# A change to a kernel

A Trainium2 kernel in raw Bass. Each change is traced through the code before it is run; then its result is given, and at the end why.

## The inputs

From the reference program:

~~~python
kernel_name = 'mk_adj_resnorm_d4_adj_r2_2f38fe'
~~~

The reference program's inputs, by name, type and shape:

~~~text
x: float32 [4096, 128]
adj: float32 [4096, 4096]
L0_gnn_W_msg: float32 [128, 128]
L0_gnn_b_msg: float32 [128]
L0_gnn_W_ih: float32 [384, 128]
L0_gnn_W_hh: float32 [384, 128]
L0_gnn_b_ih: float32 [384]
L0_gnn_b_hh: float32 [384]
L1_gnn_weight: float32 [128, 128]
L1_gnn_bias: float32 [128]
L2_gnn_Wq: float32 [128, 128]
L2_gnn_bq: float32 [128]
L2_gnn_Wk: float32 [128, 128]
L2_gnn_bk: float32 [128]
L2_gnn_Wv: float32 [128, 128]
L2_gnn_bv: float32 [128]
L2_gnn_Ws: float32 [128, 128]
L2_gnn_bs: float32 [128]
L2_gnn_Wb: float32 [384, 1]
L3_gnn_weight: float32 [128, 128]
L3_gnn_bias: float32 [128]
~~~

## The kernel

This version passes the check below. Parts that the changes do not touch are left out, as marked.

~~~python
from contextlib import ExitStack
import concourse.bass as bass
from concourse import mybir
F32 = mybir.dt.float32
F32R = mybir.dt.float32r
BF16 = mybir.dt.bfloat16
ALU = mybir.AluOpType
ACT = mybir.ActivationFunctionType
AX = mybir.AxisListType
P = 128
N = 4096
CONSTS = 6
WEIGHTS = 19
TILES = N // P
CHUNK = 512
CHUNKS = N // CHUNK
TPC = CHUNK // P
SLOTS = 8
JPS = TILES // SLOTS
H, C = 4, 32
BLOCK = 1024
BLOCKS = N // BLOCK
COLS = TPC * BLOCKS
UPB = BLOCK // P
SCORE_SCALE = 1.0 / float(C) ** 0.5
MASKED = -1.0e30
LOWEST = -1.0e20
LN_EPS = 1e-5
# ... lines 29 to 43 stand in the diff
    i = n * H + u // 2 + lead
    if i < COLS * H:
        return c, i // H, i % H
    return None if last_chunk else (c + 1, i // H - COLS, i % H)
class Steps:
    def __init__(self, *names):
        self.names = names
    def __call__(self, c, name):
        return c * len(self.names) + self.names.index(name) + 1
# ... lines 53 to 67 left out
    def bank(self, use):
        return self.BANKS[self.uses.index(use) % len(self.BANKS)]
# ... lines 70 to 81 left out
TURN_BANKS = TurnBanks()
# ... lines 83 to 85 left out
def build_program(nc, adj_cols, adj, x_tiles, x_t, w_msg, b_msg, w_ih, w_hh, b_ih, b_hh, w_gcn, b_gcn,
# ... lines 87 to 93 left out
    with ExitStack() as ctx:
        def sb(name, shape, dt=F32):
            return ctx.enter_context(nc.sbuf_tensor(name, shape, dt))
        def sem(name):
            return ctx.enter_context(nc.semaphore(name))
        k4 = sb("k4", [P, H, N], F32R)
        parts = sb("parts", [P, 2, CHUNK], F32R)
        stat_x = sb("stat_x", [P, TILES, P])
# ... lines 102 to 114 stand in the diff
        small = sb("small", [P, 340])
        taken = [0]
# ... lines 117 to 122 left out
        minus_half, half, minus_one = cut(4), cut(4), cut(4)
        dinv = cut(TILES)
        deg = cut(4)
        deg_on = cut(4)
        bn6 = cut(24)
        mean_var = cut(8).rearrange("p (t k) -> p t k", k=2)
        rstd = cut(4)
# ... lines 130 to 132 left out
        blocksum = cut(32).rearrange("p (b k) -> p b k", b=2)
        rowmax, rowsum, noedge, rrow = cut(4), cut(4), cut(4), cut(4)
        mix = cut(16)
        mix2 = cut(16)
        zz, ez, beta = cut(4), cut(4), cut(4)
        xx, mm, mh, hh = cut(4), cut(4), cut(4), cut(4)
        s1, s2, s3, s4, s5, s6, s7 = [cut(4) for _ in range(7)]
        t1, t2, t3 = [cut(4) for _ in range(3)]
        RING = SLOTS * JPS * CHUNK
# ... lines 142 to 144 left out
        colsum = arena[:, RING + 10 * CHUNK:RING + 12 * CHUNK]
# ... lines 146 to 150 left out
        cols = arena[:, 0:4 * H * BLOCK].rearrange("p (s h n) -> p s h n", s=4, h=H)
        at = 4 * H * BLOCK
        turned = arena[:, at:at + 4 * CHUNK].rearrange("p (s n) -> p s n", s=4)
# ... lines 154 to 160 stand in the diff
        x3_t = wide
        bank = ctx.enter_context(nc.psum_tensor("bank", [P, 8, CHUNK], F32))
        def tiles(ap):
            return ap.rearrange("p (t f) -> p t f", f=P)
        def per_tile(row, n=TPC):
            return row.unsqueeze(1).to_broadcast([P, n, P])
        x_in = sem("x_in")
        weights_in = sem("weights_in")
        consts_set = sem("consts_set")
        bias_dve = sem("bias_dve")
        bias_act = sem("bias_act")
# ... lines 172 to 176 left out
        gru_pe, gru_act, gru_dve, gru_pool = [sem(f"gru_{e}") for e in ("pe", "act", "dve", "pool")]
        gru_xt_in, gru_x1_out = sem("gru_xt_in"), sem("gru_x1_out")
        GP = Steps("degree", "msg", "r", "z", "n_in", "n_hid", "y_turned", "x1_turned", "support")
        GA = Steps("agg", "msg", "r", "z", "n", "x1_t")
        GV = Steps("degree", "deg_on", "hn", "rhn", "npre", "diff", "zdiff", "nz", "y", "bn6", "bn", "x1", "dinv", "scaled")
# ... lines 182 to 189 left out
        adj_landed = [sem(f"adj_landed{s}") for s in range(2)]
        q4_landed = [sem(f"q4_landed{s}") for s in range(2)]
        bias_ready = sem("bias_ready")
        scores_ready = sem("scores_ready")
        masked_ready = sem("masked_ready")
        shift_ready = sem("shift_ready")
        exp_ready = sem("exp_ready")
        unit_turned = sem("unit_turned")
# ... lines 198 to 217 stand in the diff
        HA = Steps("agg", "uu", "tanh", "ln_a", "ln_b", "w", "ww", "tanh2")
        HV = Steps("y", "bn6", "bn", "out")
        HG = Steps("un", "un_max", "p", "un_inv", "fac", "wn", "wn_max", "p2", "wn_inv", "f2", "fh", "eps", "rstd")
        block = ctx.enter_context(nc.Block())
        @block.sync
        def _(sp):
            def load_ring(layer, c, first):
                for s in range(SLOTS):
                    turn = layer * CHUNKS + c
                    if not first:
                        sp.wait_ge(ring_multiplied, (turn - 1) * SLOTS + s + 1)
# ... lines 229 to 247 left out
            def load_queries(c, t, fresh):
                if not (fresh and t < 2):
                    sp.wait_ge(scores_ready, (c * TPC + t - 1) * BLOCKS * H)
                for g in range(4):
                    sp.dma_start(parts[g * C:(g + 1) * C, t % 2, :].bitcast(F32).rearrange("p (h n) -> p h n", h=H),
                                 q4_dram[bass.ds(c, 1), g, :, :, t * P:(t + 1) * P].rearrange("o h c n -> (o c) h n")
                                 ).then_inc(q4_landed[t % 2], 16)
            def attention_loads(c, first):
                for m in range(COLS):
# ... lines 257 to 269 stand in the diff
            def store_x3(c):
                sp.wait_ge(att_dve, AV(c, "x3"))
                sp.dma_start(x3_dram[:, bass.ds(c * CHUNK, CHUNK)], x3_g).then_inc(att_x3_out, 16)
            sp.wait_ge(ring_multiplied, 2 * CHUNKS * SLOTS)
            sp.wait_ge(gcn_dve, CV(CHUNKS - 1, "root"))
            sp.wait_ge(gcn_q_out, 64 * CHUNKS)
            sp.wait_ge(gcn_k4_in, 64 * CHUNKS)
            sp.wait_ge(gcn_root_out, 16 * CHUNKS)
            sp.wait_ge(gcn_x2_out, 16 * CHUNKS)
            attention_loads(0, True)
            load_residuals(0)
            for m in range(COLS):
# ... lines 282 to 288 stand in the diff
            load_residuals(CHUNKS - 1)
            sp.wait_ge(unit_turned, CHUNKS * COLS * UPB)
# ... lines 291 to 294 left out
            sp.wait_ge(hyp_out, 16 * CHUNKS)
        @block.tensor
        def _(pe):
# ... lines 298 to 301 left out
            def product(layer, c, hooks):
                stat = stat_x if layer == 0 else stat_s
                for s in range(SLOTS):
# ... lines 305 to 310 left out
                    for hook in hooks.get(s, ()):
                        hook()
            def degree(c):
                pe.wait_ge(ring_summed, (c + 1) * SLOTS)
                for t in range(TPC):
                    for half_ in range(2):
                        last = pe.matmul(bank[:, 1, t:t + 1], colsum[:, half_ * CHUNK + t * P:half_ * CHUNK + (t + 1) * P],
                                         ones, start=(half_ == 0), stop=(half_ == 1))
                last.then_inc(gru_pe, 1)
            def message(c):
                pe.wait_ge(gru_act, GA(c, "agg"))
                pe.matmul(bank[:, 2, :], wmsg, agg_t, start=True, stop=True).then_inc(gru_pe, 1)
            def gates(c):
                pe.wait_ge(gru_act, GA(c, "msg"))
                pe.wait_ge(gru_xt_in, 16 * (c + 1))
                for g in range(2):
                    pe.matmul(bank[:, 3 + g, :], wih[:, g * P:(g + 1) * P], msg_t, start=True, stop=False)
                    pe.matmul(bank[:, 3 + g, :], whh[:, g * P:(g + 1) * P], xt_in, start=False,
                              stop=True).then_inc(gru_pe, 1)
                pe.matmul(bank[:, 5, :], wih[:, 2 * P:3 * P], msg_t, start=True, stop=True).then_inc(gru_pe, 1)
                pe.matmul(bank[:, 6, :], whh[:, 2 * P:3 * P], xt_in, start=True, stop=True).then_inc(gru_pe, 1)
            def turn_y(c):
                pe.wait_ge(gru_dve, GV(c, "y"))
                turn4(7, y_t).then_inc(gru_pe, 1)
            def turn_x1(c):
                pe.wait_ge(gru_dve, GV(c, "x1"))
                turn4(7, x_new).then_inc(gru_pe, 1)
            def support(c):
                pe.wait_ge(gru_act, GA(c, "x1_t"))
                pe.wait_ge(gru_dve, GV(c, "degree"))
                for t in range(TPC):
# ... lines 342 to 350 stand in the diff
            def turn_x2(c):
                pe.wait_ge(gcn_dve, CV(c, "x2"))
                turn4(1, x_new).then_inc(gcn_pe, 1)
            def project(c):
                pe.wait_ge(gcn_act, CA(c, "x2_t"))
                pe.matmul(bank[:, 3, :], wk[:, :], x_new_t, start=True, stop=True).then_inc(gcn_pe, 1)
                pe.matmul(bank[:, 4, :], wq[:, :], x_new_t, start=True, stop=True).then_inc(gcn_pe, 1)
                for t in range(TPC):
                    last = pe.matmul(bank[:, 5 + t // 2, (t % 2) * 256:(t % 2) * 256 + 256],
# ... lines 360 to 366 stand in the diff
                        hook()
            pe.wait_ge(x_in, 16)
# ... lines 369 to 371 left out
            with pe.Fori(1, CHUNKS) as c:
                pe.wait_ge(gru_act, GA(c - 1, "agg"))
# ... lines 374 to 380 stand in the diff
                pe.wait_ge(gcn_act, CA(c - 1, "agg"))
                product(1, c, gcn_hooks(c - 1))
            run(gcn_hooks(CHUNKS - 1))
            def scores(c, m, h, fresh):
# ... lines 385 to 387 left out
                if not (fresh and m == 0 and h < 2):
                    pe.wait_ge(masked_ready, (c * COLS + m) * H + h - 1)
# ... lines 390 to 406 left out
                    pe.wait_ge(tile_dve, TV((c - chunks) * TPC + prev[1] // BLOCKS - 1, "wide"))
                else:
                    pe.wait_ge(att_act, AA(c - chunks - 1, {"x3": "x3_t", "mx": "mx"}[prev[0]]))
            def turn_unit(c, n, u, first):
# ... lines 411 to 413 left out
                b_ = TURN_BANKS.bank(("unit", n, u))
# ... lines 415 to 449 left out
            def attention(c, first, last_chunk):
                for n in range(COLS):
                    for u in range(UPB):
                        ahead = head_ahead(c, n, u, SCORE_LEAD, last_chunk)
# ... lines 454 to 477 left out
            attention(CHUNKS - 1, False, True)
            def turn_u(c):
# ... lines 480 to 491 stand in the diff
            turn_u(last)
        @block.scalar
        def _(act):
            for ap, src in ((wmsg, w_msg), (wih, w_ih), (whh, w_hh), (bmsg, b_msg), (bih, b_ih), (bhh, b_hh),
                            (bq, b_q), (bk, b_k), (wgcn[:, :], w_gcn), (wq[:, :], w_q), (wk[:, :], w_k),
                            (wvs[:, :], w_vs), (whyp[:, :], w_hyp)):
                act.dma_start(ap, src).then_inc(weights_in, 16)
            for ap, src in ((bgcn[:, :], b_gcn), (bvs[:, :], b_vs), (hbias[:, :], b_hyp), (wbo[:, :], w_beta[0:P]),
                            (wbr[:, :], w_beta[P:2 * P]), (wb3, w_beta[2 * P:3 * P])):
                act.dma_start(ap, src.partition_broadcast(P)).then_inc(weights_in, 16)
# ... lines 502 to 578 left out
            def block_weights(c, t):
                g = c * TPC + t
                act.wait_ge(tile_dve, TV(g, "below"))
                act.activation(mix, mix, ACT.Exp, scale=SCORE_SCALE).then_inc(tile_act, 1)
# ... lines 583 to 588 left out
            def post_steps(c, x3_bank, mx_bank, wide_free):
                def beta_exp():
                    act.wait_ge(att_dve, AV(c, "zz"))
                    act.activation(ez, zz, ACT.Exp, scale=-1.0).then_inc(att_act, 1)
                def copy_x3():
                    act.wait_ge(att_pe, AP_(c, "x3_turned"))
                    act.wait_ge(tile_dve, TV(wide_free, "out"))
                    act.activation(x3_t, bank[:, x3_bank, :], ACT.Copy).then_inc(att_act, 1)
                def copy_mx():
                    act.wait_ge(att_pe, AP_(c, "mx"))
                    act.activation(mx_g, bank[:, mx_bank, :], ACT.Copy).then_inc(att_act, 1)
                def logs(name):
                    act.wait_ge(att_pool, AG(c, name))
                    act.activation(t1, s3, ACT.Ln, bias=1.0, scale=1.0).then_inc(att_act, 1)
                    act.activation(t2, s3, ACT.Ln, bias=1.0, scale=-1.0).then_inc(att_act, 1)
# ... lines 604 to 620 stand in the diff
                            elif not first:
                                copy_out(c - 1, TPC - 1)
                        if u not in VECTOR_UNITS:
                            copy_unit(c, n, u, first)
                        ahead = head_ahead(c, n, u, EXP_LEAD, last_chunk)
                        if u % 2 == 1 and ahead:
                            exponent(*ahead)
                        if (n, u) in post:
                            post[(n, u)]()
            for i in range(EXP_LEAD):
                exponent(0, i // H, i % H)
            attention(0, True, False)
# ... lines 633 to 644 stand in the diff
                else:
                    act.wait_ge(hyp_dve, HV(c - 1, "y"))
                act.dma_start(res_in, x3_dram[:, bass.ds(c * CHUNK, CHUNK)]).then_inc(hyp_in, 16)
                act.wait_ge(ring_multiplied, (2 * CHUNKS + c + 1) * SLOTS)
# ... lines 649 to 660 left out
                for t in range(TPC):
                    last = act.activation(msg_t[:, t * P:(t + 1) * P], bank[:, 1, t * P:(t + 1) * P], ACT.Relu,
                                          scale=s5[:, t:t + 1])
# ... lines 664 to 670 left out
                act.activation(t1, s7, ACT.Tanh).then_inc(hyp_act, 1)
                act.wait_ge(hyp_dve, HV(c, "out"))
                act.dma_start(out[:, bass.ds(c * CHUNK, CHUNK)], x_new).then_inc(hyp_out, 16)
            hyperbolic(0, True)
            with act.Fori(1, CHUNKS) as c:
# ... lines 676 to 690 stand in the diff
                                             mean_var[:, t, 0:1], rstd[:, t:t + 1], ALU.subtract, ALU.mult)
                return last
            dve.wait_ge(weights_in, 16 * WEIGHTS)
            dve.tensor_tensor(wbo[:, :], wbo[:, :], wb3, ALU.add).then_inc(bias_dve, 1)
            dve.tensor_tensor(wbr[:, :], wbr[:, :], wb3, ALU.subtract).then_inc(bias_dve, 1)
            dve.tensor_tensor(brz, bih[:, 0:2], bhh[:, 0:2], ALU.add).then_inc(bias_dve, 1)
# ... lines 697 to 703 left out
            def sum_slot(c, s, fresh):
# ... lines 705 to 707 left out
                if s == 0:
                    if not fresh:
                        dve.wait_ge(gru_pe, GP(c - 1, "degree"))
                    dve.tensor_tensor(colsum, lo, hi, ALU.add).then_inc(ring_summed, 1)
                else:
                    dve.wait_ge(ring_summed, c * SLOTS + s)
                    dve.tensor_tensor(colsum, colsum, lo, ALU.add).then_inc(half_summed, 1)
                    dve.wait_ge(half_summed, c * (SLOTS - 1) + s)
                    dve.tensor_tensor(colsum, colsum, hi, ALU.add).then_inc(ring_summed, 1)
            def gru_steps(c):
                def degree():
                    dve.wait_ge(gru_pe, GP(c, "degree"))
                    dve.tensor_scalar(deg, bank[:, 1, 0:4], 1.0, None, ALU.add).then_inc(gru_dve, 1)
                    dve.wait_ge(gru_dve, GV(c, "degree"))
                    dve.tensor_scalar(deg_on, deg, 0.0, None, ALU.is_gt).then_inc(gru_dve, 1)
                def gate():
                    dve.wait_ge(gru_pe, GP(c, "n_hid"))
                    dve.tensor_scalar(hn_t, bank[:, 6, :], bhh[:, 2:3], 0.5, ALU.add, ALU.mult).then_inc(gru_dve, 1)
                    dve.wait_ge(gru_dve, GV(c, "hn"))
                    dve.wait_ge(gru_act, GA(c, "r"))
                    dve.scalar_tensor_tensor(hn_t, r_t, 1.0, hn_t, ALU.add, ALU.mult).then_inc(gru_dve, 1)
                    dve.wait_ge(gru_dve, GV(c, "rhn"))
                    dve.tensor_tensor(hn_t, bank[:, 5, :], hn_t, ALU.add).then_inc(gru_dve, 1)
                def blend():
                    dve.wait_ge(gru_act, GA(c, "n"))
                    dve.tensor_tensor(y_t, xt_in, n_t, ALU.subtract).then_inc(gru_dve, 1)
                    dve.wait_ge(gru_dve, GV(c, "diff"))
                    dve.scalar_tensor_tensor(y_t, z_t, 1.0, y_t, ALU.add, ALU.mult).then_inc(gru_dve, 1)
                    dve.wait_ge(gru_dve, GV(c, "zdiff"))
                    dve.scalar_tensor_tensor(y_t, y_t, 0.5, n_t, ALU.mult, ALU.add).then_inc(gru_dve, 1)
                    dve.wait_ge(gru_dve, GV(c, "nz"))
                    dve.tensor_tensor(y_t, y_t, xt_in, ALU.add).then_inc(gru_dve, 1)
                def stats():
                    dve.wait_ge(gru_pe, GP(c, "y_turned"))
                    norm_stats(bank[:, 7, :], gru_dve, GV, c)
                def norm():
                    dve.wait_ge(gru_pool, GG(c, "rstd"))
                    normalise(x_new, bank[:, 7, :]).then_inc(gru_dve, 1)
                def scale():
                    dve.wait_ge(gru_pool, GG(c, "deg_pow"))
                    dcol = dinv[:, bass.ds(c * TPC, TPC)]
                    dve.tensor_tensor(dcol, deg, deg_on, ALU.mult).then_inc(gru_dve, 1)
                    dve.wait_ge(gru_dve, GV(c, "dinv"))
# ... lines 751 to 757 stand in the diff
                    for step in steps.get(s, ()):
                        step()
# ... lines 760 to 766 left out
            def gcn(c):
# ... lines 768 to 773 left out
                for t in range(TPC):
                    s_ = slice(t * P, (t + 1) * P)
# ... lines 776 to 800 left out
            def mask(c, m, h, first):
                t, b = m // BLOCKS, m % BLOCKS
                if h == 0:
                    dve.wait_ge(bias_ready, c * COLS + m + 1)
                    if not (first and m < 4):
                        dve.wait_ge(unit_turned, (c * COLS + m - 3) * UPB)
                dve.wait_ge(scores_ready, (c * COLS + m) * H + h + 1)
                dve.nop(nofuse=True)
# ... lines 809 to 815 stand in the diff
                    dve.tensor_scalar(shift[:, t % 2, b * H:(b + 1) * H], blockmax[:, t % 2, b * H:(b + 1) * H],
                                      -SCORE_SCALE, None, ALU.mult).then_inc(shift_ready, 1)
            def copy_unit(c, n, u, first):
                k = n * UPB + u
                dve.wait_ge(unit_turned, c * COLS * UPB + k + 1)
                if not (first and k < 4):
                    dve.wait_ge(unit_used, c * COLS * UPB + k - 3)
                dve.tensor_copy(turned[:, k % 4, :], bank[:, TURN_BANKS.bank(("unit", n, u)), :]).then_inc(unit_copied_dve, 1)
            def below_max(c, t):
                g = c * TPC + t
                bm = blockmax[:, t % 2, :].rearrange("p (b h) -> p b h", h=H)
                dve.wait_ge(masked_ready, (g + 1) * BLOCKS * H)
                dve.tensor_reduce(rowmax, bm.rearrange("p b h -> p h b"), AX.X, ALU.max).then_inc(tile_dve, 1)
# ... lines 829 to 876 stand in the diff
                def norm_x3():
                    dve.wait_ge(att_pool, AG(c, "x3sq"))
                    dve.tensor_reduce(xx, tiles(y_g), AX.X, ALU.add).then_inc(att_dve, 1)
# ... lines 880 to 908 stand in the diff
                    for u in range(UPB):
                        ahead = head_ahead(c, n, u, MASK_LEAD, last_chunk)
                        if u % 2 == 0 and ahead:
# ... lines 912 to 927 stand in the diff
                mask(0, i // H, i % H, True)
            attention(0, True, False)
# ... lines 930 to 940 stand in the diff
                dve.wait_ge(hyp_dve, HV(c, "y"))
                norm_stats(y_n, hyp_dve, HV, c)
                dve.wait_ge(hyp_pool, HG(c, "rstd"))
# ... lines 944 to 950 left out
        def _(pool):
# ... lines 952 to 965 left out
            def stage(sem_, st):
                def step(c, name, ins):
                    ins.then_inc(sem_, 1)
                    pool.wait_ge(sem_, st(c, name))
                    pool.nop(nofuse=True)
                return step
            def rsqrt_var(c, step):
                pool.nop(nofuse=True)
                step(c, "eps", pool.tensor_scalar(rstd, mean_var[:, :, 1], LN_EPS, None, ALU.add))
                step(c, "rstd", pool.tensor_tensor(rstd, rstd, minus_half, ALU.pow))
# ... lines 976 to 986 left out
            def gcn(c):
# ... lines 988 to 990 left out
                pool.wait_ge(gcn_dve, CV(c, "bn"))
                rsqrt_var(c, step)
                pool.wait_ge(gcn_k_out, 64 * (c + 1))
                for g in range(4):
                    pool.dma_start(k4[g * C:(g + 1) * C, :, bass.ds(c * CHUNK, CHUNK)].bitcast(F32),
                                   k4_dram[bass.ds(c, 1), g, :, :, :].rearrange("o h c n -> (o c) h n")
                                   ).then_inc(gcn_k4_in, 16)
            gcn(0)
            with pool.Fori(1, CHUNKS) as c:
# ... lines 1000 to 1009 stand in the diff
                def tt(name, out_, a, b, op):
                    step(c, name, pool.tensor_tensor(out_, a, b, op))
# ... lines 1012 to 1016 left out
                def beta_terms():
                    pool.wait_ge(tile_dve, TV(c * TPC + TPC - 1, "out"))
                    pool.wait_ge(att_in, 32 * (c + 1))
# ... lines 1020 to 1027 stand in the diff
                def x3sq():
                    pool.wait_ge(att_dve, AV(c, "x3"))
                    tt("x3sq", y_g, x3_g, x3_g, ALU.mult)
                def mx_terms():
                    pool.wait_ge(att_act, AA(c, "mx"))
                    pool.wait_ge(att_dve, AV(c, "xx"))
                    tt("mxsq", y_g, mx_g, mx_g, ALU.mult)
                    tt("mxhb", tiles(root_g), tiles(mx_g), per_tile(hbias[:, :]), ALU.mult)
                def norms():
                    pool.wait_ge(att_dve, AV(c, "mh"))
# ... lines 1038 to 1042 left out
                def argument():
# ... lines 1044 to 1049 left out
                def coefficients():
# ... lines 1051 to 1062 left out
                    tt("den_inv", s3, s7, minus_one, ALU.pow)
                    ts("a_num", s6, s6, hb[:, 3:4], ALU.add)
                    tt("a_g", s6, s6, s4, ALU.mult)
# ... lines 1066 to 1073 stand in the diff
                    tt("hn", s1, hh, half, ALU.pow)
                    ts("hn_max", s1, s1, MIN_NORM, ALU.max)
                    ts("pn", s3, s1, MAX_NORM, ALU.min)
                def factor():
                    pool.wait_ge(att_act, AA(c, "ln_d"))
                    tt("fa", t1, t1, t2, ALU.subtract)
# ... lines 1080 to 1087 stand in the diff
                post = post_steps(c - 1) if not first else {}
                for n in range(COLS):
                    for half_ in range(2):
                        if half_ == 1:
                            ahead = n + BIAS_LEAD
                            if ahead < COLS:
# ... lines 1094 to 1101 stand in the diff
            with pool.Fori(1, CHUNKS - 1) as c:
                attention(c, False, False)
# ... lines 1104 to 1111 stand in the diff
                step(c, "un", pool.tensor_tensor(s2, s1, half, ALU.pow))
                step(c, "un_max", pool.tensor_scalar(s2, s2, MIN_NORM, None, ALU.max))
# ... lines 1114 to 1123 left out
                step(c, "fac", pool.tensor_tensor(s5, s5, t2, ALU.mult))
# ... lines 1125 to 1172 left out
~~~

## The check

Each version is built for the chip and then run in the instruction-level simulator with its race detector on. The run must end, and the outputs must be finite and agree with the reference within bounds. A version can fail by a data race, a semaphore race, a deadlock, NaN or inf, wrong values, a read of memory that it has not written, or a refusal by the build. The simulator fills memory that was never written with NaN and refuses most reads of bytes that still belong to an earlier tile.

## Change 1, to the kernel above

~~~diff
--- before.py
+++ after.py
@@ -29,15 +29,15 @@
 MIN_NORM = 1e-15
 MAX_NORM = 1.0 - 0.004
 ARTANH_MAX = 1.0 - 1e-7
-VECTOR_UNITS = (1, 4, 6)
+VECTOR_UNITS = (0, 2, 4, 6)
 SCORE_LEAD = 11
 MASK_LEAD = 10
 EXP_LEAD = 6
-BIAS_LEAD = 4
+BIAS_LEAD = 6
 USE_LAG = 3
 OUT_AT = 5
-X3_AT = (5, 3)
-MX_AT = (6, 3)
+X3_AT = (6, 5)
+MX_AT = (7, 5)
 def is_zero(c):
     return isinstance(c, int) and c == 0
 def head_ahead(c, n, u, lead, last_chunk):
@@ -102,13 +102,10 @@
         stat_s = sb("stat_s", [P, TILES, P])
         arena = sb("arena", [P, 25600])
         ident = sb("ident", [P, P])
-        wgcn = sb("wgcn", [P, P])
-        wq = sb("wq", [P, P])
-        wk = sb("wk", [P, P])
-        wvs = sb("wvs", [P, 2 * P])
+        early = sb("early", [P, 8 * P])
+        wgcn, wq, wk, bgcn = [early[:, i * P:(i + 1) * P] for i in range(4)]
+        wvs, bvs = early[:, 4 * P:6 * P], early[:, 6 * P:8 * P]
         whyp = sb("whyp", [P, P])
-        bgcn = sb("bgcn", [P, P])
-        bvs = sb("bvs", [P, 2 * P])
         wbo = sb("wbo", [P, P])
         wbr = sb("wbr", [P, P])
         hbias = sb("hbias", [P, P])
@@ -154,7 +151,8 @@
         at += 4 * CHUNK
         adj_in = arena[:, at:at + 2 * BLOCK].rearrange("p (s n) -> p s n", s=2)
         at += 2 * BLOCK
-        maskbias = arena[:, at:at + BLOCK].bitcast(BF16).rearrange("p (s n) -> p s n", s=2)
+        maskbias = [half_[:, i * BLOCK:(i + 1) * BLOCK] for half_ in
+                    (arena[:, at:at + BLOCK].bitcast(BF16), early[:, :].bitcast(BF16)) for i in range(2)]
         at += BLOCK
         o_t, wide, o_n, root_g, x2_g, y_g, x3_g, mx_g = [arena[:, at + i * CHUNK:at + (i + 1) * CHUNK]
                                                         for i in range(8)]
@@ -198,20 +196,21 @@
         unit_copied_act = sem("unit_copied_act")
         unit_copied_dve = sem("unit_copied_dve")
         unit_used = sem("unit_used")
-        tile_pe, tile_act, tile_dve = sem("tile_pe"), sem("tile_act"), sem("tile_dve")
+        tile_pe, tile_act, tile_dve, tile_pool = [sem(f"tile_{e}") for e in ("pe", "act", "dve", "pool")]
         TP = Steps("turned")
         TA = Steps("weights", "copied")
-        TV = Steps("rowmax", "below", "wsum", "rowsum", "noedge", "guard", "recip", "mix", "wide", "out")
+        TV = Steps("rowmax", "below", "wide", "out")
+        TG = Steps("wsum", "pair", "rowsum", "noedge", "guard", "recip", "mix")
         att_pe, att_act, att_dve, att_pool = [sem(f"att_{e}") for e in ("pe", "act", "dve", "pool")]
         att_in, att_x3_out = sem("att_in"), sem("att_x3_out")
         AP_ = Steps("x3_turned", "mx")
         AA = Steps("ez", "x3_t", "mx", "ln_a", "ln_b", "tanh", "ln_c", "ln_d")
-        AV = Steps("zz", "one_ez", "beta", "y", "bn6", "bn", "x3", "xx", "mm", "mh", "scaled_bias", "h", "hh", "xt")
-        AG = Steps("zo", "zr", "z", "diff", "sum", "eps", "rstd", "x3sq", "mxsq", "mxhb",
+        AV = Steps("zz", "one_ez", "beta", "bn6", "bn", "x3", "xx", "mm", "mh", "hh")
+        AG = Steps("zo", "zr", "z", "diff", "sum", "root_b", "y", "eps", "rstd", "x3sq", "mxsq", "mxhb",
                    "xn", "xn_max", "mn", "mn_max", "xn_min", "a", "a_half", "xn_inv", "arg", "arg2",
                    "g_min", "mn_inv", "g", "g2", "x2", "xy", "xy2", "x2y2", "den", "den_max", "den_inv",
-                   "a_num", "a_g", "A", "b_num", "B", "hsq", "hn", "hn_max", "pn", "fa", "fa_half",
-                   "hn_inv", "fac")
+                   "a_num", "a_g", "A", "b_num", "B", "bias_b", "mx_a", "h", "hsq", "hn", "hn_max", "pn", "fa", "fa_half",
+                   "hn_inv", "fac", "xt")
         hyp_pe, hyp_act, hyp_dve, hyp_pool = [sem(f"hyp_{e}") for e in ("pe", "act", "dve", "pool")]
         hyp_in, hyp_out, hyp_sub = sem("hyp_in"), sem("hyp_out"), sem("hyp_sub")
         HP = Steps("turned")
@@ -257,13 +256,13 @@
                     if m % BLOCKS == 0:
                         load_queries(c, m // BLOCKS, first)
                     load_mask(c, m, first)
-                    if m == 5 and not first:
+                    if m == 8 and not first:
                         load_residuals(c - 1)
-                    if m == 11 and not first:
+                    if m == 15 and not first:
                         store_x3(c - 1)
             def load_residuals(c):
                 if not is_zero(c):
-                    sp.wait_ge(att_dve, AV(c - 1, "xt"))
+                    sp.wait_ge(att_pool, AG(c - 1, "xt"))
                     sp.wait_ge(att_x3_out, 16 * c)
                 sp.dma_start(x2_g, x2_dram[:, bass.ds(c * CHUNK, CHUNK)]).then_inc(att_in, 16)
                 sp.dma_start(root_g, root_dram[:, bass.ds(c * CHUNK, CHUNK)]).then_inc(att_in, 16)
@@ -282,7 +281,7 @@
                 if m % BLOCKS == 0:
                     load_queries(1, m // BLOCKS, False)
                 load_mask(1, m, False)
-                if m == 11:
+                if m == 15:
                     store_x3(0)
             with sp.Fori(2, CHUNKS) as c:
                 attention_loads(c, False)
@@ -342,9 +341,9 @@
                     last = pe.matmul(bank[:, 1, t * P:(t + 1) * P], x_new_t[:, t * P:(t + 1) * P], wgcn[:, :],
                                      start=True, stop=True)
                 last.then_inc(gru_pe, 1)
-            def gru_hooks(c):
-                return {0: [lambda: degree(c), lambda: message(c)], 1: [lambda: gates(c)], 4: [lambda: turn_y(c)],
-                        5: [lambda: turn_x1(c)], 6: [lambda: support(c)]}
+            def gru_hooks(c, support_at=SLOTS - 1):
+                return {0: [lambda: degree(c), lambda: message(c)], 1: [lambda: gates(c)], 3: [lambda: turn_y(c)],
+                        5: [lambda: turn_x1(c)], support_at: [lambda: support(c)]}
             def turn_agg(c):
                 pe.wait_ge(gcn_act, CA(c, "agg"))
                 turn4(1, agg_t).then_inc(gcn_pe, 1)
@@ -360,7 +359,7 @@
                                      x_new_t[:, t * P:(t + 1) * P], wvs[:, :], start=True, stop=True)
                 last.then_inc(gcn_pe, 1)
             def gcn_hooks(c):
-                return {0: [lambda: turn_agg(c)], 3: [lambda: turn_x2(c)], 4: [lambda: project(c)]}
+                return {0: [lambda: turn_agg(c)], 4: [lambda: turn_x2(c)], 5: [lambda: project(c)]}
             def run(hooks):
                 for s in sorted(hooks):
                     for hook in hooks[s]:
@@ -374,7 +373,7 @@
                 product(0, c, gru_hooks(c - 1))
             pe.wait_ge(gru_act, GA(CHUNKS - 1, "agg"))
             pe.wait_ge(gru_dve, GV(CHUNKS - 2, "scaled"))
-            hooks = gru_hooks(CHUNKS - 1)
+            hooks = gru_hooks(CHUNKS - 1, support_at=6)
             hooks[6] = hooks[6] + [lambda: pe.wait_ge(gru_dve, GV(CHUNKS - 1, "scaled"))]
             product(1, 0, hooks)
             with pe.Fori(1, CHUNKS) as c:
@@ -480,12 +479,12 @@
                 pe.wait_ge(hyp_act, HA(c, "agg"))
                 turn4(1, agg_t).then_inc(hyp_pe, 1)
             last = CHUNKS - 1
-            pe.wait_ge(att_dve, AV(last - 1, "xt"))
+            pe.wait_ge(att_pool, AG(last - 1, "xt"))
             def final_out():
                 pe.wait_ge(tile_act, TA(last * TPC + TPC - 1, "copied"))
                 turn4(1, o_t).then_inc(tile_pe, 1)
             product(2, 0, {0: [final_out], 2: [lambda: turn_x3(last, 2)], 3: [lambda: mobius_product(last, 3)],
-                           6: [lambda: pe.wait_ge(att_dve, AV(last, "xt"))]})
+                           6: [lambda: pe.wait_ge(att_pool, AG(last, "xt"))]})
             with pe.Fori(1, CHUNKS) as c:
                 pe.wait_ge(hyp_act, HA(c - 1, "agg"))
                 product(2, c, {0: [lambda: turn_u(c - 1)]})
@@ -604,17 +603,14 @@
                 def arg_tanh():
                     act.wait_ge(att_pool, AG(c, "arg2"))
                     act.activation(s4, s4, ACT.Tanh).then_inc(att_act, 1)
-                return {(3, 3): beta_exp, (5, 4): copy_x3, (6, 4): copy_mx, (9, 3): lambda: logs("xn_min"),
-                        (10, 3): arg_tanh, (13, 7): lambda: logs("pn")}
+                return {(3, 3): beta_exp, (6, 6): copy_x3, (7, 6): copy_mx, (9, 7): lambda: logs("xn_min"),
+                        (10, 7): arg_tanh, (14, 7): lambda: logs("pn")}
             def attention(c, first, last_chunk):
                 post = {} if first else post_steps(c - 1, TURN_BANKS.bank(("x3",)), TURN_BANKS.bank(("mx",)), c * TPC)
                 for n in range(COLS):
                     for u in range(UPB):
-                        if n % BLOCKS == 0 and u == 0:
-                            if n > 0:
-                                block_weights(c, n // BLOCKS - 1)
-                            elif not first:
-                                block_weights(c - 1, TPC - 1)
+                        if n % BLOCKS == BLOCKS - 1 and u == 4:
+                            block_weights(c, n // BLOCKS)
                         if n % BLOCKS == 0 and u == 2:
                             if n > 0:
                                 copy_out(c, n // BLOCKS - 1)
@@ -633,12 +629,11 @@
             with act.Fori(1, CHUNKS - 1) as c:
                 attention(c, False, False)
             attention(CHUNKS - 1, False, True)
-            block_weights(CHUNKS - 1, TPC - 1)
             copy_out(CHUNKS - 1, TPC - 1)
             final = post_steps(CHUNKS - 1, 2, 3, TILES - 1)
             for place in sorted(final):
                 final[place]()
-            act.wait_ge(att_dve, AV(CHUNKS - 1, "xt"))
+            act.wait_ge(att_pool, AG(CHUNKS - 1, "xt"))
             def hyperbolic(c, first):
                 if first:
                     act.wait_ge(att_x3_out, 16 * CHUNKS)
@@ -676,15 +671,19 @@
                 hyperbolic(c, False)
         @block.vector
         def _(dve):
-            def norm_stats(src, sem_, st, c):
+            def row_stats(src, sem_):
                 for t in range(TPC):
                     last = dve.bn_stats(bn6[:, 6 * t:6 * t + 6], src[:, t * P:(t + 1) * P])
                 last.then_inc(sem_, 1)
+            def mean_and_var(sem_, st, c):
                 dve.wait_ge(sem_, st(c, "bn6"))
                 dve.nop(nofuse=True)
                 for t in range(TPC):
                     last = dve.bn_aggr(mean_var[:, t, :], bn6[:, 6 * t:6 * t + 6])
                 last.then_inc(sem_, 1)
+            def norm_stats(src, sem_, st, c):
+                row_stats(src, sem_)
+                mean_and_var(sem_, st, c)
             def normalise(dst, src):
                 for t in range(TPC):
                     last = dve.tensor_scalar(dst[:, t * P:(t + 1) * P], src[:, t * P:(t + 1) * P],
@@ -751,7 +750,7 @@
                     dve.wait_ge(gru_pe, GP(c, "support"))
                     dve.tensor_tensor(stat_s[:, bass.ds(c * TPC, TPC), :], tiles(bank[:, 1, :]),
                                       dcol.unsqueeze(2).to_broadcast([P, TPC, P]), ALU.mult).then_inc(gru_dve, 1)
-                return {0: [degree], 2: [gate], 3: [blend], 4: [stats], 5: [norm], 6: [scale]}
+                return {0: [degree], 2: [gate, blend], 4: [stats], 5: [norm], 7: [scale]}
             def sums(c, fresh, steps):
                 for s in range(SLOTS):
                     sum_slot(c, s, fresh)
@@ -809,7 +808,7 @@
                 i = b * H + h
                 dve.tensor_tensor_reduce(out=cols[:, m % 4, h, :],
                                          in0=bank[:, 2 * (h % 2):2 * (h % 2) + 2, :].rearrange("p b n -> p (b n)"),
-                                         in1=maskbias[:, m % 2, :], scale=1.0, scalar=LOWEST, op0=ALU.add,
+                                         in1=maskbias[m % 4], scale=1.0, scalar=LOWEST, op0=ALU.add,
                                          op1=ALU.max, accum_out=blockmax[:, t % 2, i:i + 1]).then_inc(masked_ready, 1)
                 if h == H - 1:
                     dve.wait_ge(masked_ready, (c * COLS + m) * H + H)
@@ -829,48 +828,30 @@
                 dve.wait_ge(tile_dve, TV(g, "rowmax"))
                 dve.tensor_tensor(mix.rearrange("p (b h) -> p b h", h=H), bm,
                                   rowmax.unsqueeze(1).to_broadcast([P, BLOCKS, H]), ALU.subtract).then_inc(tile_dve, 1)
-            def combine(c, t, b_):
+            def weigh(c, t, b_):
                 g = c * TPC + t
-                dve.wait_ge(tile_act, TA(g, "weights"))
-                dve.wait_ge(exp_ready, (g + 1) * BLOCKS * H)
-                dve.tensor_tensor(mix2, mix, blocksum[:, t % 2, :], ALU.mult).then_inc(tile_dve, 1)
-                dve.wait_ge(tile_dve, TV(g, "wsum"))
-                dve.tensor_reduce(rowsum, mix2.rearrange("p (b h) -> p h b", h=H), AX.X, ALU.add).then_inc(tile_dve, 1)
-                dve.wait_ge(tile_dve, TV(g, "rowsum"))
-                dve.tensor_scalar(noedge, rowsum, 0.0, None, ALU.is_equal).then_inc(tile_dve, 1)
-                dve.wait_ge(tile_dve, TV(g, "noedge"))
-                dve.tensor_tensor(rowsum, rowsum, noedge, ALU.add).then_inc(tile_dve, 1)
-                dve.wait_ge(tile_dve, TV(g, "guard"))
-                dve.reciprocal(rrow, rowsum).then_inc(tile_dve, 1)
-                dve.wait_ge(tile_dve, TV(g, "recip"))
-                dve.tensor_tensor(mix.rearrange("p (b h) -> p b h", h=H), mix.rearrange("p (b h) -> p b h", h=H),
-                                  rrow.unsqueeze(1).to_broadcast([P, BLOCKS, H]), ALU.mult).then_inc(tile_dve, 1)
-                dve.wait_ge(tile_dve, TV(g, "mix"))
+                dve.wait_ge(tile_pool, TG(g, "mix"))
                 dve.wait_ge(tile_pe, TP(g, "turned"))
                 dve.tensor_tensor(wide.rearrange("p (k f) -> p k f", f=C), bank[:, b_, :].rearrange("p (k f) -> p k f", f=C),
                                   mix.unsqueeze(2).to_broadcast([P, BLOCKS * H, C]), ALU.mult).then_inc(tile_dve, 1)
+            def add_blocks(c, t):
+                g = c * TPC + t
                 dve.wait_ge(tile_dve, TV(g, "wide"))
                 dve.tensor_reduce(o_n[:, t * P:(t + 1) * P].rearrange("p (f h) -> p h f", h=H),
                                   wide.rearrange("p (b h f) -> p h f b", b=BLOCKS, h=H), AX.X,
                                   ALU.add).then_inc(tile_dve, 1)
-            def post_steps(c, ahead=0):
+            def post_steps(c):
                 def beta_logit():
                     dve.wait_ge(att_pool, AG(c, "z"))
                     dve.tensor_reduce(zz, tiles(y_g), AX.X, ALU.add).then_inc(att_dve, 1)
-                def mix_root():
+                def gate():
                     dve.wait_ge(att_act, AA(c, "ez"))
                     dve.tensor_scalar(ez, ez, 1.0, None, ALU.add).then_inc(att_dve, 1)
                     dve.wait_ge(att_dve, AV(c, "one_ez"))
                     dve.reciprocal(beta, ez).then_inc(att_dve, 1)
-                    dve.wait_ge(att_dve, AV(c, "beta"))
-                    dve.wait_ge(att_pool, AG(c, "sum"))
-                    for t in range(TPC):
-                        s_ = slice(t * P, (t + 1) * P)
-                        last = dve.scalar_tensor_tensor(y_g[:, s_], root_g[:, s_], beta[:, t:t + 1], x2_g[:, s_],
-                                                        ALU.mult, ALU.add)
-                    last.then_inc(att_dve, 1)
-                    dve.wait_ge(att_dve, AV(c, "y"))
-                    norm_stats(y_g, att_dve, AV, c)
+                def stats():
+                    dve.wait_ge(att_pool, AG(c, "y"))
+                    row_stats(y_g, att_dve)
                 def norm():
                     dve.wait_ge(att_pool, AG(c, "rstd"))
                     normalise(x3_g, y_g).then_inc(att_dve, 1)
@@ -880,29 +861,15 @@
                 def norm_mx():
                     dve.wait_ge(att_pool, AG(c, "mxsq"))
                     dve.tensor_reduce(mm, tiles(y_g), AX.X, ALU.add).then_inc(att_dve, 1)
+                def bias_mx():
                     dve.wait_ge(att_pool, AG(c, "mxhb"))
                     dve.tensor_reduce(mh, tiles(root_g), AX.X, ALU.add).then_inc(att_dve, 1)
-                def mobius_sum():
-                    dve.wait_ge(att_pool, AG(c, "B"))
-                    for t in range(TPC):
-                        s_ = slice(t * P, (t + 1) * P)
-                        last = dve.tensor_scalar(root_g[:, s_], hbias[:, :], s7[:, t:t + 1], None, ALU.mult)
-                    last.then_inc(att_dve, 1)
-                    dve.wait_ge(att_dve, AV(c, "scaled_bias"))
-                    for t in range(TPC):
-                        s_ = slice(t * P, (t + 1) * P)
-                        last = dve.scalar_tensor_tensor(mx_g[:, s_], mx_g[:, s_], s6[:, t:t + 1], root_g[:, s_],
-                                                        ALU.mult, ALU.add)
-                    last.then_inc(att_dve, 1)
                 def norm_h():
                     dve.wait_ge(att_pool, AG(c, "hsq"))
                     dve.tensor_reduce(hh, tiles(y_g), AX.X, ALU.add).then_inc(att_dve, 1)
-                def log_map():
-                    dve.wait_ge(att_pool, AG(c, "fac"))
-                    dve.tensor_tensor(stat_s[:, bass.ds(c * TPC, TPC), :], tiles(mx_g),
-                                      s1.unsqueeze(2).to_broadcast([P, TPC, P]), ALU.mult).then_inc(att_dve, 1)
-                return {5: [beta_logit], 7: [mix_root], 9: [norm], 12: [norm_x3], 16: [norm_mx], 23: [mobius_sum],
-                        25: [norm_h], 30: [log_map]}
+                return {(2, 5): beta_logit, (3, 5): gate, (4, 7): stats,
+                        (5, 1): lambda: mean_and_var(att_dve, AV, c), (6, 3): norm, (7, 3): norm_x3,
+                        (8, 5): norm_mx, (9, 1): bias_mx, (13, 5): norm_h}
             def attention(c, first, last_chunk):
                 post = post_steps(c - 1) if not first else {}
                 for n in range(COLS):
@@ -912,16 +879,17 @@
                             mask(*ahead, first and n < COLS - BLOCKS)
                         if u in VECTOR_UNITS:
                             copy_unit(c, n, u, first)
-                        if n % BLOCKS == 0 and u == 7:
-                            if n > 0:
-                                combine(c, n // BLOCKS - 1, TURN_BANKS.bank(("out", n)))
-                            elif not first:
-                                combine(c - 1, TPC - 1, TURN_BANKS.bank(("out", 0)))
-                        if n % BLOCKS == BLOCKS - 1 and u == 7:
+                        if n % BLOCKS == 0 and not (first and n == 0):
+                            done = (c, n // BLOCKS - 1) if n > 0 else (c - 1, TPC - 1)
+                            if u == 6:
+                                weigh(*done, TURN_BANKS.bank(("out", n)))
+                        if n % BLOCKS == 1 and u == 1 and not (first and n == 1):
+                            done = (c, n // BLOCKS - 1) if n > 1 else (c - 1, TPC - 1)
+                            add_blocks(*done)
+                        if n % BLOCKS == BLOCKS - 1 and u == 1:
                             below_max(c, n // BLOCKS)
-                        if u in (3, 7):
-                            for step in post.get(2 * n + u // 4, ()):
-                                step()
+                        if (n, u) in post:
+                            post[(n, u)]()
             dve.wait_ge(ring_multiplied, 2 * CHUNKS * SLOTS)
             dve.wait_ge(bias_dve, 6)
             for i in range(MASK_LEAD):
@@ -930,11 +898,11 @@
             with dve.Fori(1, CHUNKS - 1) as c:
                 attention(c, False, False)
             attention(CHUNKS - 1, False, True)
-            combine(CHUNKS - 1, TPC - 1, 1)
+            weigh(CHUNKS - 1, TPC - 1, 1)
+            add_blocks(CHUNKS - 1, TPC - 1)
             final = post_steps(CHUNKS - 1)
-            for slot in sorted(final):
-                for step in final[slot]:
-                    step()
+            for place in sorted(final):
+                final[place]()
             def hyperbolic(c):
                 dve.wait_ge(hyp_pool, HG(c, "fh"))
                 dve.tensor_tensor(y_n, msg_t, res_in, ALU.add).then_inc(hyp_dve, 1)
@@ -1000,10 +968,10 @@
                 gcn(c)
             def mask_bias(c, m, first):
                 pool.wait_ge(adj_landed[m % 2], 16 * (c * COLS // 2 + m // 2 + 1))
-                if not (first and m < 2):
-                    pool.wait_ge(masked_ready, (c * COLS + m - 1) * H)
+                if not (first and m < 4):
+                    pool.wait_ge(masked_ready, (c * COLS + m - 3) * H)
                 pool.nop(nofuse=True)
-                pool.tensor_scalar(maskbias[:, m % 2, :], adj_in[:, m % 2, :], 0.0, MASKED, ALU.is_equal,
+                pool.tensor_scalar(maskbias[m % 4], adj_in[:, m % 2, :], 0.0, MASKED, ALU.is_equal,
                                    ALU.mult).then_inc(bias_ready, 1)
             def post_steps(c):
                 step = stage(att_pool, AG)
@@ -1020,8 +988,13 @@
                     tt("zo", tiles(y_g), tiles(o_n), per_tile(wbo[:, :]), ALU.mult)
                     tt("zr", tiles(mx_g), tiles(root_g), per_tile(wbr[:, :]), ALU.mult)
                     tt("z", y_g, y_g, mx_g, ALU.add)
+                def residual_terms():
                     tt("diff", root_g, root_g, o_n, ALU.subtract)
                     tt("sum", x2_g, x2_g, o_n, ALU.add)
+                def blend():
+                    pool.wait_ge(att_dve, AV(c, "beta"))
+                    tt("root_b", tiles(root_g), tiles(root_g), beta.unsqueeze(2).to_broadcast([P, TPC, P]), ALU.mult)
+                    tt("y", y_g, root_g, x2_g, ALU.add)
                 def rs():
                     pool.wait_ge(att_dve, AV(c, "bn"))
                     rsqrt_var(c, step)
@@ -1066,8 +1039,11 @@
                     tt("A", s6, s6, s3, ALU.mult)
                     ts("b_num", s7, s5, -1.0, ALU.mult, 1.0, ALU.add)
                     tt("B", s7, s7, s3, ALU.mult)
-                def hsq():
-                    pool.wait_ge(att_dve, AV(c, "h"))
+                def mobius_sum():
+                    tt("bias_b", tiles(root_g), per_tile(hbias[:, :]), s7.unsqueeze(2).to_broadcast([P, TPC, P]),
+                       ALU.mult)
+                    tt("mx_a", tiles(mx_g), tiles(mx_g), s6.unsqueeze(2).to_broadcast([P, TPC, P]), ALU.mult)
+                    tt("h", mx_g, mx_g, root_g, ALU.add)
                     tt("hsq", y_g, mx_g, mx_g, ALU.mult)
                 def norms_h():
                     pool.wait_ge(att_dve, AV(c, "hh"))
@@ -1080,8 +1056,24 @@
                     ts("fa_half", t1, t1, 0.5, ALU.mult)
                     tt("hn_inv", s1, s1, minus_one, ALU.pow)
                     tt("fac", s1, s1, t1, ALU.mult)
-                return {2: [beta_terms], 8: [rs], 10: [x3sq], 14: [mx_terms], 17: [norms], 19: [argument],
-                        21: [coefficients], 24: [hsq], 26: [norms_h], 28: [factor]}
+                    tt("xt", stat_s[:, bass.ds(c * TPC, TPC), :], tiles(mx_g), s1.unsqueeze(2).to_broadcast([P, TPC, P]),
+                       ALU.mult)
+                return {3: beta_terms, 5: residual_terms, 8: blend, 10: rs, 13: x3sq, 16: mx_terms, 18: norms,
+                        20: argument, 22: coefficients, 24: mobius_sum, 28: norms_h, 31: factor}
+            def block_mix(c, t):
+                g = c * TPC + t
+                step = stage(tile_pool, TG)
+                pool.wait_ge(tile_act, TA(g, "weights"))
+                pool.wait_ge(exp_ready, (g + 1) * BLOCKS * H)
+                step(g, "wsum", pool.tensor_tensor(mix2, mix, blocksum[:, t % 2, :], ALU.mult))
+                step(g, "pair", pool.tensor_tensor(mix2[:, 0:2 * H], mix2[:, 0:2 * H], mix2[:, 2 * H:4 * H], ALU.add))
+                step(g, "rowsum", pool.tensor_tensor(rowsum, mix2[:, 0:H], mix2[:, H:2 * H], ALU.add))
+                step(g, "noedge", pool.tensor_scalar(noedge, rowsum, 0.0, None, ALU.is_equal))
+                step(g, "guard", pool.tensor_tensor(rowsum, rowsum, noedge, ALU.add))
+                step(g, "recip", pool.tensor_tensor(rrow, rowsum, minus_one, ALU.pow))
+                step(g, "mix", pool.tensor_tensor(mix.rearrange("p (b h) -> p b h", h=H),
+                                                  mix.rearrange("p (b h) -> p b h", h=H),
+                                                  rrow.unsqueeze(1).to_broadcast([P, BLOCKS, H]), ALU.mult))
             pool.wait_ge(bias_dve, 6)
             pool.wait_ge(bias_act, 3)
             def attention(c, first, last_chunk):
@@ -1094,8 +1086,10 @@
                                 mask_bias(c, ahead, first)
                             elif not last_chunk:
                                 mask_bias(c + 1, ahead - COLS, False)
-                        for step in post.get(2 * n + half_, ()):
-                            step()
+                        if half_ == 1 and n % BLOCKS == BLOCKS - 1:
+                            block_mix(c, n // BLOCKS)
+                        if 2 * n + half_ in post:
+                            post[2 * n + half_]()
             for m in range(BIAS_LEAD):
                 mask_bias(0, m, True)
             attention(0, True, False)
@@ -1104,8 +1098,7 @@
             attention(CHUNKS - 1, False, True)
             final = post_steps(CHUNKS - 1)
             for slot in sorted(final):
-                for step in final[slot]:
-                    step()
+                final[slot]()
             def hyperbolic(c):
                 step = stage(hyp_pool, HG)
                 pool.wait_ge(hyp_act, HA(c, "uu"))
~~~

### Trace

1. Hunks in order.
 - Constants: VECTOR_UNITS, BIAS_LEAD 4→6, X3_AT, MX_AT.
 - `early` [128,1024] F32 replaces six weight tensors; it also holds `maskbias[2]` and `maskbias[3]`.
 - Steps: TV shrinks; TG and `tile_pool` are new; AV and AG move entries.
 - SP: residual load m 5→8, x3 store 11→15, waits on AG "xt".
 - PE: `turn_y` 4→3, `support` 6→7 (6 in the last chunk), gcn hooks one slot later; "xt" waits move to `att_pool`.
 - ACT: `block_weights` to (n%4==3, u==4); post places move.
 - DVE: stats split; gru `blend` 3→2, `scale` 6→7; `combine` splits into `weigh` and `add_blocks`; post places move.
 - Pool: four mask slots, `block_mix`, residual blend, Möbius sum and "xt".

2. `early`. 8*128 F32 is 1024 words, or 2048 BF16, which makes two slots of BLOCK=1024. The slices 0..3, 4:6, 6:8 are disjoint. Could Pool overwrite weights still in use? `mask_bias(0, 2, True)` waits on `adj_landed[0]`. SP's loads follow `gcn_dve >= CV(CHUNKS-1,"root")`, `gcn_q_out`, `gcn_k4_in` and `gcn_x2_out`, so the projections reading wq, wk and wvs have been evacuated, and wgcn was used earlier. Those waits close it.

3. Four mask slots. Slot m%4 was last read for block m-4; `masked_ready >= (c*COLS + m - 3)*H` covers block m-4. For m=6 that is 12, heads of blocks 0..2. At n=2, m=8 asks for 20; DVE masks head 19 at n=2, u=2 (8+1+10). Pool has no earlier stall on DVE beyond that, so the lead can be met. At n=15 Pool needs mask 5 of the next chunk, which SP issues before its m==8 residual wait on the "xt" that Pool runs in slot 31. No cycle.

4. `block_mix`. `below_max` runs at DVE (3,1), `block_weights` at ACT (3,4), `block_mix` in Pool n=3 half 1, `weigh` at DVE (4,6), `add_blocks` at (5,1). TV counts go rowmax, below, wide, out in that order; TA goes weights, copied. `minus_one` is a [P,4] cut, as are `rowsum` and `rrow`; all operands are SBUF, legal for Pool. `stage` waits after every step, which the Trainium skill demands for dependent work across the GPSIMD cores. `mix` is rewritten only at the next `below_max`, after `add_blocks` waited for "wide".

5. The `wide`/`x3_t` alias. `copy_x3` at ACT (6,6) waits for "out" of tile 0, given at DVE (5,1). The next `weigh` is at DVE (8,6). Has PE read `x3_t` by then? `norm_mx` at (8,5) waits for "mxsq", which waits for AA "mx", which follows the matmul. Closed.

6. Residual chain. `o_n` is read through "sum" in slot 5; DVE overwrites it at (5,1), after `stats` at (4,7) waited for AG "y". `root_b` waits for "beta"; "y" overwrites `y_g` after zz was reduced. `hsq` overwrites `y_g` after `norms` waited for "mh", later than "mm". AG order matches the Pool slots 3, 5, 8, 10, 13, 16, 18, 20, 22, 24, 28, 31.

7. GRU schedule and bank 1. Three uses: `degree(c)` writes `bank[:, 1, t:t + 1]`; `support(c)` writes all of `bank[:, 1, ...]`; DVE `scale(c)` reads `tiles(bank[:, 1, :])`. Question: does the next `degree` wait until the previous `scale` has read the bank?

8. The PE loop is `pe.wait_ge(gru_act, GA(c - 1, "agg"))` then `product(0, c, gru_hooks(c - 1))`. Trip c=2: hook 0 degree(1), message(1); hook 7 support(1). Trip c=3: hook 0 degree(2). Its only own wait is `pe.wait_ge(ring_summed, (c + 1) * SLOTS)`, 24 for chunk 2.

9. On DVE, `sums` issues `sum_slot(c, s, fresh)` and then `steps.get(s)`. The hook pairing and the wait `GP(c - 1, "degree")` in slot 0 put gru_steps(1) beside sums of chunk 2. `ring_summed` reaches 24 at `sum_slot(2, 7)`. Before the change `scale` sat at 6, ahead of that increment, so 24 implied that scale(1) had been issued earlier on the in-order engine. Now `7: [scale]` runs after `sum_slot(2, 7)`. The count 24 is reached before scale(1) begins, while it still waits for "support".

10. Other orders for degree(2) after scale(1). The loop wait is GA(2,"agg"), an ACT copy of the product, with a count that also covers x1_t(1); support(1) itself waits for x1_t(1) on PE, before scale. `product` slot 0 of chunk 3 needs the ring slot reloaded; the printed wait is on `ring_multiplied`. message(2) follows degree. No printed one involves GV "scaled". The only such PE waits are for CHUNKS-2 and CHUNKS-1 around product(1,0), so the loop trips are uncovered. Hidden lines of ring loading, product and ACT could add a wait, but none printed does.

11. Consequence: PE writes bank 1 columns 0:4 while DVE may read all 512 columns of it for scale(1). The Trainium skill's PSUM page says two engines on one bank and quadrant must be guarded, and that the hardware does not arbitrate. The race appears from chunk 1's scale on. If values slipped, stat_s columns would be wrong too, but the unordered accesses come first.

12. Last chunk: degree(CHUNKS-1) is preceded by `GV(CHUNKS - 2, "scaled")`, and `support_at=6` puts support before the `scaled` wait that product slot 7 needs. That part is consistent. `turn_y` at 3 follows `blend` at DVE slot 2; `norm` at 5 still waits on Pool's "rstd".

13. Weighing: the attention moves close on printed waits. The GRU move takes away the ordering that `ring_summed` gave bank 1. The forecast is a data race between PE `degree` of one chunk and DVE `scale` of the one before; the residual doubt is a wait in unprinted lines.

Verdict before the run: it fails with a data race (chance of passing: 27 in 100).

### Result

The version failed with a data race.

~~~text
PsumBankConflict: PSUM bank conflict (core 0): DVE READ(bank) and the earlier PE WRITE(bank) both use PSUM bank 1, partitions 0-31, and nothing orders them: the earlier instruction is PE instruction #101 and engine DVE is only synchronized with PE instructions through #91.
Prior Instruction I-795 :  PE Matmult out=[dt.float32@bank_set+514:[[4096, 128], [1, 1]]] in=[dt.float32@small_set+11:[[340, 128], [1, 1]], dt.float32@arena_set+22272:[[25600, 128], [1, 128]]] start_tensor_calc=False stop_tensor_calc=True tile_size=(128, 128) tile_position=(0, 0) 
Current Instruction I-7866 : DVE TensorTensor out=[dt.float32@stat_s_set:R[DVE_tmp_7871][[4096, 128], [1, 512]]] in=[dt.float32@bank_set+512:[[4096, 128], [1, 512]], dt.float32@small_set:R[DVE_tmp_7858][[340, 128], [1, 4], [0, 128]]] op=AluOpType.mult  update:S[gru_dve]++1
~~~

## Trying a fix

Steps 7 to 11 found it. The earlier write, PE #101 at `bank_set+514`, is `degree` with t=2, half_=1; the current DVE read from `bank_set+512`, incrementing `gru_dve`, is `scale`. PE must wait for every `gru_dve` step of earlier chunks before `degree`.

~~~diff
--- before.py
+++ after.py
@@ -312,4 +312,5 @@
             def degree(c):
                 pe.wait_ge(ring_summed, (c + 1) * SLOTS)
+                pe.wait_ge(gru_dve, c * len(GV.names))
                 for t in range(TPC):
                     for half_ in range(2):
~~~

GV has 14 names and "scaled" is its last, so 14*c counts exactly through scale(c-1), and zero lets chunk 0 pass. No cycle arises: scale(c-1) needs support(c-1), which PE issued in the preceding product, and DVE reaches it without degree(c). The later places and `support_at` stay. The risk is a second fault in the GRU or attention moves, particularly in unprinted waits, which this early race could have hidden. Chance of passing: 77 in 100.

The patched version passed the check.

The run confirms that the added wait orders the pair and that no second fault shows in the simulator; the patched version was not run on a chip. It cures the fault: 14*c is exactly scale(c-1), while `7: [scale]` stays. It gives up the overlap of `degree(c)` and the PE work behind it with scale(c-1). A "scaled" wait beside `GA(c - 1, "agg")` would also serve, but sooner, ahead of the whole product.

## Why change 1 failed

Two engines on one PSUM bank and quadrant need an order: the Trainium skill's PSUM page gives the rule. It says that the chip does not arbitrate but raises `PSUM_COLLISION` and returns wrong data, so a chip run is exposed whenever the two overlap (not run). Before the change `6: [scale]` stood ahead of `sum_slot(c, 7)` on the in-order DVE, so the full `ring_summed` count implied it.

The trace in hindsight. The forecast was right, and by the true cause: step 9 decided it. Three details are false. Step 1, "gcn hooks one slot later": `turn_agg` stays at 0, and only `turn_x2` and `project` move. Step 7, "Three uses": the GRU steps have four, since DVE also reads `bank[:, 1, 0:4]` into `deg`. Step 11, "The race appears from chunk 1's scale on": degree(1) waits for 16, reached at `sum_slot(1, 7)` before scale(0), so it starts with chunk 0's scale. Step 10 left open a wait in hidden ring, product or ACT lines; the message settles that none orders the pair. Step 9's pairing of gru_steps(1) with chunk 2 was inferred from the printed `GP(c - 1, "degree")` wait. The patched version passed, so the attention moves brought no second fault that the check finds.

To carry over. When a step moves past an instruction whose increment another engine waits on, list every buffer and PSUM bank whose reuse relied on that step being issued before the increment, including the next chunk's writer.
